# A change to a kernel

A Trainium2 kernel in raw Bass. Each change is traced through the code before it is run; then its result is given, and at the end why.

## The inputs

The reference program's inputs, by name, type and shape:

~~~text
x: float32 [2, 64, 1024]
ctx_4096: float32 [2, 1024, 1024]
L0_xattn_x1_scale: float32 [1]
L0_xattn_x1_zp: float32 [1]
L0_xattn_x2_scale: float32 [1]
L0_xattn_x2_zp: float32 [1]
L0_attn_Wq: float32 [1024, 1024]
L0_attn_Wk: float32 [256, 1024]
L0_attn_Wv: float32 [256, 1024]
L0_attn_Wo: float32 [1024, 1024]
L0_ffn_qweight: int8 [1024, 1024]
L0_ffn_scales: float32 [1024]
L0_ffn_bias: float32 [1024]
L0_ffn_lora_A: float32 [16, 1024]
L0_ffn_lora_B: float32 [1024, 16]
~~~

## The kernel

This version passes the check below. Parts that the changes do not touch are left out, as marked.

~~~python
import struct
from contextlib import ExitStack
import concourse.bass as bass
from concourse import mybir
P = 128
B, T, E = 2, 64, 1024
KT = E // P
HALF = 512
HKV, DH = 8, 32
A, R = 2, 4
G = 4
LORA_R = 16
LORA_SCALE = 2.0
EPS = 1e-5
GROUPS, TG = 4, 32
KEYS = [TG, 2 * TG]
HIGH_BYTE = 0x64
BF16_ONE = 0x3F80
HALF_BASE = 1024.0
HALF_FILL = struct.unpack("<f", bytes([0, HIGH_BYTE, 0, HIGH_BYTE]))[0]
WIDEN = [(0, slice(0, 4)), (0, slice(4, 8)), (1, slice(0, 4)), (1, slice(4, 8))]
FILLS = [(0, 4), (4, 4), (8, 4), (12, 4)]
UNITS = B * KT
# ... lines 24 to 30 left out
ALU = mybir.AluOpType
ACT = mybir.ActivationFunctionType
AX = mybir.AxisListType
PIECES = [(0, 2), (2, 2), (4, 4)]
LAST_PIECES = [slice(0, HALF), slice(HALF, E)]
QUARTER = HALF // 2
OUT_PIECES = [(0, HALF // 2), (HALF // 2, HALF), (HALF + HALF // 2, HALF // 2)]
A_COLS = 2 * LORA_R
WO_PIECES = [(0, 2 * P), (2 * P, 4 * P), (6 * P, 2 * P)]
WO_PAD = 16
def unit(b, k):
    return k * B + b
C_ID, C_COS, C_SIN = 0, P, P + DH
C_ALL = P + 2 * DH
X_PAR, X_ID, X_MASK = E, E + 4, E + 4 + P // 2
X_ALL = X_MASK + T // 2
S1, S2, Z1, Z2 = range(4)
def build(nc, x, ctx_in, ctx_last, consts, wk_in, wv_in, wq_in, wo_in, qwT, aT, bT, bias, scales, out):
    with ExitStack() as es:
        def sb(name, shape, dt):
            return es.enter_context(nc.sbuf_tensor(name, shape, dt))
        def sem(name):
            return es.enter_context(nc.semaphore(name))
        def at(name, address, shape, dt):
            return nc.alloc_sbuf_tensor_at(name, shape, dt, offset=address)
        banks = es.enter_context(nc.psum_tensor("bank", [P, 8 * HALF], F32))
        bank = [banks[:, i * HALF:(i + 1) * HALF] for i in range(8)]
        raw = sb("raw", [P, UNITS * E], F32)
        raw_at = nc.sbuf_base - 4 * UNITS * E
        turned = sb("turned", [P, 4 * E], F32)
        turned_at = nc.sbuf_base - 16 * E
        ctxq = sb("ctxq", [P, UNITS * E], F16)
        ctx_bytes = ctxq[:, :].bitcast(U8).rearrange("p (n two) -> p n two", two=2)
        wq = sb("wq", [P, 2, KT, HALF], F32)
        wq_at = nc.sbuf_base - 4 * KT * E
        wk = sb("wk", [P, KT, R * A * DH], F32)
        wv = sb("wv", [P, KT, R * A * DH], F32)
        cst = sb("cst", [P, C_ALL], F32)
        sc = sb("sc", [P, 9], F32)
        z_u8 = sb("z_u8", [P, 1], U8)
        x_row = sb("x_row", [P, X_ALL], F32)
        xs, par = x_row[:, 0:E], x_row[:, X_PAR:X_ID]
        identb, mask = x_row[:, X_ID:X_MASK].bitcast(BF16), x_row[:, X_MASK:X_ALL].bitcast(BF16)
        x0r = sb("x0r", [P, E], F32)
        x1 = sb("x1", [P, E], F32)
        x1c = sb("x1c", [P, E], F32)
        nrm = sb("nrm", [P, E], F32)
        nT = sb("nT", [P, KT, P], F32)
        y_u8 = sb("y_u8", [P, E], U8)
        warmb = sb("warmb", [P, HALF], BF16)
        q1 = sb("q1", [P, E], BF16)
        q1T = sb("q1T", [P, KT, P], BF16)
# ... lines 83 to 88 left out
        sqsum = sb("sqsum", [P, 3], F32)
        rs = sb("rs", [P, 3, 5], F32)
        rot_tab = sb("rot_tab", [P, 2 * DH], F32)
        rowsum = sb("rowsum", [P, 2], F32)
        warm = sb("warm", [P, 1], F32)
        kr = sb("kr", [P, A * R * DH], F32)
        v2 = sb("v2", [P, A * R * DH], F32)
        kT = sb("kT", [P, 2, A * R * TG], F32)
# ... lines 97 to 117 left out
        att = ctxq[:, :].bitcast(F32)
        sS, eS = (att[:, c0:c0 + 2048].rearrange("p (a r h b k) -> p a r h b k", a=A, r=R, h=2, b=B)
                  for c0 in (0, 2048))
        pT = att[:, 4096:6144].rearrange("p (a r h q) -> p a r h q", a=A, r=R, h=2)
        qr = att[:, 6144:7168]
        rot = att[:, 7168:8192]
        qT = turned[:, 0:E].rearrange("p (a r q) -> p a r q", a=A, r=R)
        x1T = turned[:, 2 * E:3 * E].rearrange("p (k t) -> p k t", k=KT)
        cT = turned[:, E:2 * E].rearrange("p (k t) -> p k t", k=KT)
        base = turned[:, 2 * E:3 * E]
        outs = att[:, 0:E]
        sq_out = rot
        ident = cst[:, C_ID:C_ID + P]
        cos, sin = rot_tab[:, 0:DH], rot_tab[:, DH:2 * DH]
        XT = [None, [bank[0], bank[1]], [bank[2], bank[3], bank[4]]]
        MTP = bank[6]
        XP = [bank[0], bank[1]]
        QP, KP, VP = [bank[6], bank[7]], bank[7], bank[1]
        SCO = [bank[2], bank[3], bank[4], bank[5]]
        score_banks = banks[:, 2 * HALF:6 * HALF].rearrange("p (b h n) -> p b h n", b=B, h=2)
        PTP = [[bank[0], bank[6]], [bank[2], bank[4]]]
        CTP = [[bank[1], bank[0]], [bank[3], bank[5]]]
        WOP = [bank[0], bank[6], bank[7]]
        FFP = [bank[5], bank[7], bank[1]]
        LDP = bank[0]
        LUP = [bank[6], bank[2]]
        s_cst, s_x = sem("ident_ready"), sem("x_params_ident_and_mask_loaded")
        s_tabs = sem("rotary_loaded")
        s_ctx = [sem(f"ctx{c}_loaded") for c in range(KT - 1 + len(LAST_PIECES))]
        s_wq = [sem(f"wq{c}_loaded") for c in range(4)]
        s_wk, s_wv = [sem(f"wk{c}_loaded") for c in range(2)], sem("wv_loaded")
        s_wo = [sem(f"wo{c}_loaded") for c in range(4)]
        s_qw, s_scl, s_bia = sem("qw_loaded"), sem("scales_loaded"), sem("bias_loaded")
        s_aT, s_bT = sem("aT_loaded"), sem("bT_loaded")
        s_out = sem("out_stored")
        s_warm = sem("warm_ready")
        s_wb = sem("keep_warm_operand_ready")
# ... lines 155 to 160 left out
        s_nw = sem("newton_step")
# ... lines 162 to 173 left out
        s_mean = sem("mean_ready")
        s_psum = sem("first_sums_added")
        s_nt = sem("turned")
        s_x1T = sem("x1_turned_in_sbuf")
        s_nT = sem("nT_ready")
        s_sq = sem("squares_summed")
        s_tab = sem("rotation_tables_ready")
        s_q = sem("q_done")
        s_k = sem("k_done")
        s_v = sem("v_done")
        s_v2 = sem("v2_ready")
        s_rp = sem("rotation_products")
        s_rk = sem("rotated")
        s_qT = sem("qT_ready")
        s_kTo, s_kTp = sem("keys_of_own_group_turned"), sem("keys_of_group_ahead_copied")
        s_z = sem("masked_exponentials_zeroed")
        s_pe = sem("even_probabilities_ready")
        s_s = sem("scores_done")
        s_max = sem("rowmax_ready")
        s_sub = sem("scores_shifted")
        s_exp = sem("exp_ready")
        s_pt = sem("exp_transposed")
        s_pT = sem("pT_ready")
        s_c = sem("attention_done")
        s_sum = sem("rowsum_ready")
# ... lines 199 to 213 left out
        def halves():
            return [(h, slice(h * HALF, (h + 1) * HALF)) for h in range(2)]
        def ctx_words(b, k, cols):
            if k < KT - 1:
                return raw[:, unit(b, k) * E + cols.start:unit(b, k) * E + cols.stop]
            half0 = cols.start - cols.start % HALF
            at0 = unit(0, k) * E + B * half0 + b * HALF + cols.start - half0
            width = cols.stop - cols.start
            return raw[:, at0:at0 + width]
        def scores_of(h, a):
            n = KEYS[h]
            return score_banks[:, :, h, a * R * n:(a + 1) * R * n].rearrange("p b (r k) -> p b r k", r=R)
        def of_parity(tile, h, a):
            return tile[:, a, :, h, :, 0:KEYS[h]].rearrange("p r b k -> p b r k")
        def attention(a, b):
            return (cT[:, 4 * a:4 * a + 4, b * T:(b + 1) * T].rearrange("p i (h t) -> p i h t", h=2),
                    CTP[a][b][:, 0:2 * P].rearrange("p (h i t) -> p i h t", h=2, i=G))
        def ffn_out(j):
            at0 = A_COLS if j == 0 else 0
            return FFP[j][:, at0:at0 + OUT_PIECES[j][1]]
        def wide(piece):
            h, ks = piece
            cols = slice(h * HALF, (h + 1) * HALF)
            return qwf[:, ks, cols], qw8[:, ks, cols]
        def fill(engine, c):
            u0, n = FILLS[c]
            words = ctxq[:, u0 * E:(u0 + n) * E].bitcast(F32)
            engine.memset(words, HALF_FILL).then_inc(s_fill[c], 1)
        @block.sync
        def _(sp):
            sp.dma_start(x_row[:, :], x).then_inc(s_x, 16)
            raw_v = raw[:, :].rearrange("p (k b n) -> p k b n", k=KT, b=B)
            last_words = raw[:, B * (KT - 1) * E:]
            for k in range(KT - 1):
                sp.dma_start(raw_v[:, k], ctx_in[k]).then_inc(s_ctx[k], 16)
            for j, cols in enumerate(LAST_PIECES):
                c0, c1 = B * cols.start, B * cols.stop
                sp.dma_start(last_words[:, c0:c1], ctx_last[:, c0:c1]).then_inc(s_ctx[KT - 1 + j], 16)
            for c in range(2):
                ks = slice(4 * c, 4 * c + 4)
                sp.dma_start(wk[:, ks, :], wk_in[:, ks, :]).then_inc(s_wk[c], 16)
            sp.dma_start(cst[:, P:C_ALL], consts).then_inc(s_tabs, 16)
            for c in range(4):
                h, kk = divmod(c, 2)
                ks = slice(4 * kk, 4 * kk + 4)
                sp.dma_start(wq[:, h, ks, :], wq_in[c]).then_inc(s_wq[c], 16)
                if c == 0:
                    sp.dma_start(aTs[:, :, :], aT.rearrange("p (k n) -> p k n", k=KT)).then_inc(s_aT, 16)
                    sp.dma_start(bTs[:, :], bT).then_inc(s_bT, 16)
                if c == 2:
                    sp.dma_start(wv[:, :, :], wv_in).then_inc(s_wv, 16)
            sp.wait_ge(s_u8, B * (KT - 1) + len(LAST_PIECES))
            sp.wait_ge(s_u8a, 1 + 2 * len(LAST_PIECES))
            for c in range(4):
                sp.dma_start(wo[:, 2 * c:2 * c + 2, :], wo_in[c]).then_inc(s_wo[c], 16)
            sp.dma_start(qw_words, qwT.rearrange("(k p) n -> p k n", p=P)).then_inc(s_qw, 16)
            sp.dma_start(bia, bias.partition_broadcast(P)).then_inc(s_bia, 16)
            sp.dma_start(scl, scales.partition_broadcast(P)).then_inc(s_scl, 16)
            for j, (at0, n) in enumerate(OUT_PIECES):
                sp.wait_ge(s_fin, j + 1)
                sp.dma_start(out[:, at0:at0 + n], outs[:, at0:at0 + n]).then_inc(s_out, 16)
            sp.wait_ge(s_out, 16 * len(OUT_PIECES))
        @block.scalar
        def _(act):
            def deviation(i):
                act.wait_ge(s_var, i + 1)
                nc.scalar.activation(rs[:, i, 1:2], rs[:, i, 0:1], ACT.Sqrt).then_inc(s_sd, 1)
            def squares(i):
                if i == 1:
                    act.wait_ge(s_mean, 1)
                    nc.scalar.activation(sq_out, x1[:, :], ACT.Square, bias=mean1,
                                         accum_out=sqsum[:, i:i + 1]).then_inc(s_sq, 1)
                else:
                    act.wait_ge(s_x2, len(WO_PIECES))
                    nc.scalar.activation(sq_out, nrm[:, :], ACT.Square,
                                         accum_out=sqsum[:, i:i + 1]).then_inc(s_sq, 1)
            act.wait_ge(s_warm, 1)
            nc.scalar.activation(warm[:, :], warm[:, :], ACT.Sqrt).then_inc(s_warm, 1)
            act.wait_ge(s_x, 16)
            deviation(0)
            act.wait_ge(s_y, 1)
            nc.scalar.activation(q1[:, :], y_u8[:, :], ACT.Identity, bias=sc[:, 3:4],
                                 accum_out=rowsum[:, 0:1]).then_inc(s_q1, 1)
            act.wait_ge(s_q1t, 1)
            nc.scalar.activation(q1T[:, :, :], XT[1][0][:, :].bitcast(BF16), ACT.Copy).then_inc(s_q1T, 1)
            nc.scalar.activation(ident, identb, ACT.Copy).then_inc(s_cst, 1)
            act.wait_ge(s_fill[3], 1)
            def quantise_second(k, cols):
                u = unit(1, k)
                nc.scalar.activation(ctx_bytes[:, u * E:(u + 1) * E, 0][:, cols], ctx_words(1, k, cols),
                                     ACT.Identity, scale=sc[:, 1:2], bias=par[:, Z2:Z2 + 1]).then_inc(s_u8a, 1)
            act.wait_ge(s_ctx[KT - 2], 16)
            quantise_second(KT - 2, LAST_PIECES[0])
            for j, cols in enumerate(LAST_PIECES):
                act.wait_ge(s_ctx[KT - 1 + j], 16)
                for c0 in (cols.start, cols.start + QUARTER):
                    quantise_second(KT - 1, slice(c0, c0 + QUARTER))
            for j, done in enumerate((1, 3)):
                act.wait_ge(s_nt, done)
                nc.scalar.activation(x1T[:, 4 * j:4 * j + 4, :], XT[1][j][:, :], ACT.Copy).then_inc(s_x1T, 1)
            squares(1)
            deviation(1)
            nc.scalar.activation(warm[:, :], warm[:, :], ACT.Exp).then_inc(s_warm, 1)
            act.wait_ge(s_kTo, 1)
            for g in (1, 3):
                nc.scalar.activation(kT[g * TG:(g + 1) * TG, 0, :], kT[(g - 1) * TG:g * TG, 1, :],
                                     ACT.Copy).then_inc(s_kTp, 1)
            def exponent(a, h):
                act.wait_ge(s_sub, 2 * a + 2 - h)
                nc.scalar.activation(of_parity(eS, h, a), of_parity(sS, h, a), ACT.Exp,
                                     scale=float(DH) ** -0.5).then_inc(s_exp, 1)
            def take_pT(a, h):
                act.wait_ge(s_pt, 2 * a + 2 - h)
                nc.scalar.activation(pT[:, a, :, h, :], PTP[a][h][:, :].rearrange("p (r q) -> p r q", r=R),
                                     ACT.Copy).then_inc(s_pT, 1)
            def take_attention(a, b):
                act.wait_ge(s_c, a + 1)
                nc.scalar.activation(*attention(a, b), ACT.Copy).then_inc(s_cT, 1)
            def take_values():
                act.wait_ge(s_v, 1)
                act.wait_ge(s_nw, 8)
                nc.scalar.activation(v2[:, :], VP[:, 0:2 * P], ACT.Copy, scale=rs[:, 1, 4:5]).then_inc(s_v2, 1)
            def sum_wo(n, k):
                act.wait_ge(s_wo[k // 2], 16)
                if n >= 2:
                    act.wait_ge(s_ws, n - 1)
                nc.scalar.activation(unused[n % 2], wo[:, k, :], ACT.Copy,
                                     accum_out=wo_sum[:, k:k + 1]).then_inc(s_ws, 1)
            exponent(0, 1)
            exponent(0, 0)
            sum_wo(0, 0)
            take_pT(0, 1)
            sum_wo(1, 1)
            sum_wo(2, 2)
            take_values()
            take_pT(0, 0)
            take_attention(0, 0)
            take_attention(0, 1)
            sum_wo(3, 4)
            exponent(1, 1)
            exponent(1, 0)
            sum_wo(4, 5)
            take_pT(1, 1)
            take_pT(1, 0)
            take_attention(1, 0)
            nc.scalar.activation(warm[:, :], warm[:, :], ACT.Sqrt).then_inc(s_warm, 1)
            act.wait_ge(s_qw, 16)
            nc.scalar.activation(*wide(WIDEN[3]), ACT.Copy).then_inc(s_qwf, 1)
            for j, (at0, n) in enumerate(WO_PIECES):
                act.wait_ge(s_nt, len(PIECES) + j + 1)
                nc.scalar.activation(n_hi[:, at0 // P:(at0 + n) // P, :], XT[2][j][:, 0:n], ACT.Copy).then_inc(s_hi, 1)
            squares(2)
            act.wait_ge(s_ff, 1)
            nc.scalar.activation(dn4.rearrange("p (c n) -> p c n", c=4),
                                 FFP[0][:, 0:A_COLS].unsqueeze(1).to_broadcast([P, 4, A_COLS]),
                                 ACT.Copy).then_inc(s_dn, 1)
            deviation(2)
            act.wait_ge(s_ldT, 1)
            nc.scalar.activation(lora[:, :], LDP[:, 0:P], ACT.Copy, scale=LORA_SCALE).then_inc(s_lh, 1)
        @block.gpsimd
        def _(pool):
# ... lines 375 to 380 left out
            for a in range(A):
                nc.gpsimd.memset(eS[:, a, :, 0, :, TG:2 * TG], 0.0).then_inc(s_z, 1)
            pool.wait_ge(s_bT, 16)
            nc.gpsimd.tensor_copy(bF[:, :], bTs[:, :]).then_inc(s_bh, 1)
            pool.wait_ge(s_bh, 1)
            for q in (1, 3):
                rows = slice(q * P // 4, (q + 1) * P // 4)
                nc.gpsimd.tensor_tensor(bF[rows, :], bTs[rows, :], bF[rows, :], ALU.subtract).then_inc(s_bF, 1)
            pool.wait_ge(s_bF, 2)
            def divide_even(a):
                e4 = of_parity(eS, 0, a)
                pool.wait_ge(s_inv, 2 * a + 2)
                nc.gpsimd.tensor_tensor(e4, e4, rinv[:, a, 0].unsqueeze(3).to_broadcast([P, B, R, TG]),
                                        ALU.mult).then_inc(s_pe, 1)
# ... lines 395 to 406 left out
        def _(dve):
            nc.vector.memset(warm[:, :], 1.0).then_inc(s_warm, 1)
            fill(nc.vector, 0)
            def newton(i):
                dve.wait_ge(s_sd, i + 1)
                nc.vector.reciprocal(rs[:, i, 2:3], rs[:, i, 1:2]).then_inc(s_nw, 1)
                dve.wait_ge(s_nw, 4 * i + 1)
                nc.vector.scalar_tensor_tensor(out=rs[:, i, 3:4], in0=rs[:, i, 2:3], scalar=rs[:, i, 0:1],
                                               in1=rs[:, i, 2:3], op0=ALU.mult, op1=ALU.mult).then_inc(s_nw, 1)
                dve.wait_ge(s_nw, 4 * i + 2)
                nc.vector.tensor_scalar(rs[:, i, 3:4], rs[:, i, 3:4], -0.5, 1.5, ALU.mult, ALU.add).then_inc(s_nw, 1)
                dve.wait_ge(s_nw, 4 * i + 3)
                nc.vector.tensor_tensor(rs[:, i, 4:5], rs[:, i, 3:4], rs[:, i, 2:3], ALU.mult).then_inc(s_nw, 1)
                dve.wait_ge(s_nw, 4 * i + 4)
            def turn_and_centre():
                dve.wait_ge(s_x1, len(LAST_PIECES))
                nc.vector.tensor_scalar(mean1, psum[:, 1, 0:1], psum[:, 1, 1:2], -1.0 / E,
                                        ALU.add, ALU.mult).then_inc(s_mean, 1)
                dve.wait_ge(s_nt, 2)
                for j, (k, n) in enumerate(PIECES):
                    dve.wait_ge(s_x1T, 1 if j < 2 else 2)
                    nc.vector.scalar_tensor_tensor(out=nT[:, k:k + n, :], in0=MTP[:, 0:P].unsqueeze(1).to_broadcast([P, n, P]),
                                                   scalar=-1.0 / E, in1=x1T[:, k:k + n, :], op0=ALU.mult,
                                                   op1=ALU.add).then_inc(s_nT, 1)
            def x2_centred(j):
                at0, n = WO_PIECES[j]
                cols = slice(at0, at0 + n)
                skip = 1 if j == 0 else 0
                dve.wait_ge(s_o, j + 1)
                nc.vector.tensor_tensor(nrm[:, cols], WOP[j][:, skip:skip + n], x1c[:, cols], ALU.add).then_inc(s_x2, 1)
            def split_low(j):
                k, n = WO_PIECES[j][0] // P, WO_PIECES[j][1] // P
                dve.wait_ge(s_hi, j + 1)
                nc.vector.tensor_tensor(n_lo[:, k:k + n, :], XT[2][j][:, 0:n * P].rearrange("p (k t) -> p k t", k=n),
                                        n_hi[:, k:k + n, :], ALU.subtract).then_inc(s_lo, 1)
            def variance(i):
                dve.wait_ge(s_sq, i)
                nc.vector.tensor_scalar(rs[:, i, 0:1], sqsum[:, i:i + 1], 1.0 / E, EPS,
                                        ALU.mult, ALU.add).then_inc(s_var, 1)
# ... lines 446 to 450 left out
            dve.wait_ge(s_mv, 1)
            nc.vector.tensor_scalar(rs[:, 0, 0:1], mv[:, 1:2], EPS, None, ALU.add).then_inc(s_var, 1)
            nc.vector.reciprocal(sc[:, 0:2], par[:, S1:S2 + 1])
            nc.vector.tensor_copy(z_u8[:, :], par[:, Z1:Z1 + 1])
            nc.vector.tensor_tensor(sc[:, 2:3], par[:, S1:S1 + 1], par[:, S2:S2 + 1], ALU.mult)
            nc.vector.tensor_scalar(sc[:, 4:5], par[:, Z2:Z2 + 1], HALF_BASE, None, ALU.add).then_inc(s_sc, 1)
            dve.wait_ge(s_sc, 1)
            nc.vector.tensor_scalar(sc[:, 3:4], z_u8[:, :], -1.0, None, ALU.mult)
# ... lines 459 to 471 left out
            def quantise(b, k, cols):
                u = unit(b, k)
                to = ctx_bytes[:, u * E:(u + 1) * E, 0]
                nc.vector.tensor_scalar(to[:, cols], ctx_words(b, k, cols), sc[:, 1:2], par[:, Z2:Z2 + 1],
                                        ALU.mult, ALU.add).then_inc(s_u8, 1)
# ... lines 477 to 480 left out
            for k in range(KT - 1):
# ... lines 482 to 486 left out
                if k % 2 == 0:
                    dve.wait_ge(s_fill[k // 2], 1)
                for b in range(B if k < KT - 2 else 1):
                    quantise(b, k, slice(0, E))
            quantise(1, KT - 2, LAST_PIECES[1])
            for j, cols in enumerate(LAST_PIECES):
                dve.wait_ge(s_ctx[KT - 1 + j], 16)
                quantise(0, KT - 1, cols)
            dve.wait_ge(s_x0r, 1)
            for j, cols in enumerate(LAST_PIECES):
                dve.wait_ge(s_xp, j + 1)
                nc.vector.scalar_tensor_tensor(out=x1[:, cols], in0=XP[j][:, 0:cols.stop - cols.start], scalar=sc[:, 2:3],
                                               in1=x0r[:, cols], op0=ALU.mult, op1=ALU.add,
                                               accum_out=psum[:, 1, j:j + 1]).then_inc(s_x1, 1)
            turn_and_centre()
            variance(1)
            newton(1)
            dve.wait_ge(s_tabs, 16)
            nc.vector.tensor_scalar(rot_tab[:, :], cst[:, C_COS:C_COS + 2 * DH], rs[:, 1, 4:5], None,
                                    ALU.mult).then_inc(s_tab, 1)
            def rotate(n, src, dst, tmp, heads):
                s4 = src.rearrange("p (h d) -> p h d", d=DH)
                d3 = dst.rearrange("p (h d) -> p h d", d=DH)
                t3 = tmp.rearrange("p (h d) -> p h d", d=DH)
                hd = DH // 2
                nc.vector.tensor_tensor(d3, s4, cos.unsqueeze(1).to_broadcast([P, heads, DH]), ALU.mult)
                nc.vector.tensor_tensor(t3[:, :, 0:hd], s4[:, :, hd:DH],
                                        sin[:, 0:hd].unsqueeze(1).to_broadcast([P, heads, hd]), ALU.mult)
                nc.vector.tensor_tensor(t3[:, :, hd:DH], s4[:, :, 0:hd],
                                        sin[:, hd:DH].unsqueeze(1).to_broadcast([P, heads, hd]),
                                        ALU.mult).then_inc(s_rp, 1)
                dve.wait_ge(s_rp, n + 1)
                nc.vector.tensor_tensor(dst, dst, tmp, ALU.add).then_inc(s_rk, 1)
# ... lines 520 to 522 left out
            dve.wait_ge(s_rk, 1)
            nc.vector.transpose(kT[:, 1, :], kr[:, :]).then_inc(s_kTo, 1)
            def turn_queries(a):
                dve.wait_ge(s_rk, a + 2)
                nc.vector.transpose(qT[:, a].rearrange("p r q -> p (r q)"),
                                    qr[:, a * HALF:(a + 1) * HALF]).then_inc(s_qT, 1)
            dve.wait_ge(s_q, 1)
            rotate(1, QP[0][:, :], qr[:, 0:HALF], rot[:, 0:HALF], 16)
            turn_queries(0)
            def row_sum(k):
                dve.wait_ge(s_wo[k // 2], 16)
                nc.vector.tensor_reduce(wo_sum[:, k:k + 1], wo[:, k, :], AX.X, ALU.add).then_inc(s_wsv, 1)
            def shift(a, h):
                n = 2 * a + 2 - h
                dve.wait_ge(s_s, a + 1)
                s4, top = scores_of(h, a), rmax[:, a, h]
                nc.vector.tensor_reduce(top, s4, AX.X, ALU.max).then_inc(s_max, 1)
                dve.wait_ge(s_max, n)
                nc.vector.tensor_tensor(of_parity(sS, h, a), s4, top.unsqueeze(3).to_broadcast([P, B, R, KEYS[h]]),
                                        ALU.subtract).then_inc(s_sub, 1)
            def probabilities(a, h):
                n = 2 * a + 2 - h
                e4 = of_parity(eS, h, a)
                dve.wait_ge(s_exp, n)
                nc.vector.tensor_reduce(rsum[:, a, h], e4, AX.X, ALU.add).then_inc(s_sum, 1)
                dve.wait_ge(s_sum, n)
                nc.vector.reciprocal(rinv[:, a, h], rsum[:, a, h]).then_inc(s_inv, 1)
                if h == 1:
                    dve.wait_ge(s_inv, n)
                    nc.vector.tensor_tensor(e4, e4, rinv[:, a, h].unsqueeze(3).to_broadcast([P, B, R, KEYS[h]]),
                                            ALU.mult).then_inc(s_p, 1)
            shift(0, 1)
            shift(0, 0)
            probabilities(0, 1)
            probabilities(0, 0)
            dve.wait_ge(s_q, 2)
            rotate(2, QP[1][:, :], qr[:, HALF:E], rot[:, HALF:E], 16)
            turn_queries(1)
            row_sum(3)
            shift(1, 1)
            shift(1, 0)
            probabilities(1, 1)
            probabilities(1, 0)
            row_sum(6)
            row_sum(7)
            dve.wait_ge(s_c, 2)
            nc.vector.tensor_copy(*attention(1, 1)).then_inc(s_cTd, 1)
            dve.wait_ge(s_o, 1)
            nc.vector.tensor_scalar(mean[:, 2:3], WOP[0][:, 0:1], -1.0 / E, mean1,
                                    ALU.mult, ALU.add).then_inc(s_mean, 1)
            dve.wait_ge(s_mean, 2)
            nc.vector.tensor_scalar(x1c[:, :], x1[:, :], mean[:, 2:3], None, ALU.add).then_inc(s_x1c, 1)
            dve.wait_ge(s_x1c, 1)
            x2_centred(0)
            x2_centred(1)
            def residual(x2_pieces, c0, c1):
                dve.wait_ge(s_x2, x2_pieces)
                nc.vector.scalar_tensor_tensor(out=base[:, c0:c1], in0=nrm[:, c0:c1], scalar=mean[:, 2:3],
                                               in1=bia[:, c0:c1], op0=ALU.subtract, op1=ALU.add).then_inc(s_x2b, 1)
            split_low(0)
            dve.wait_ge(s_bia, 16)
# ... lines 584 to 594 left out
            def scaled(j):
                at0, n = OUT_PIECES[j]
                cols = slice(at0, at0 + n)
                dve.wait_ge(s_ff, j + 1)
                nc.vector.scalar_tensor_tensor(out=outs[:, cols], in0=ffn_out(j), scalar=rs[:, 2, 4:5],
                                               in1=scl[:, cols], op0=ALU.mult, op1=ALU.mult).then_inc(s_t, 1)
            def final(j):
                at0, n = OUT_PIECES[j]
                cols = slice(at0, at0 + n)
                dve.wait_ge(s_t, j + 1)
                dve.wait_ge(s_xl, 1 if at0 + n <= HALF else 2)
                nc.vector.tensor_tensor(outs[:, cols], outs[:, cols], base[:, cols], ALU.add).then_inc(s_fin, 1)
            def add_lora(h):
                cols = slice(h * HALF, (h + 1) * HALF)
                dve.wait_ge(s_x2b, h + 1)
                dve.wait_ge(s_lu, h + 1)
                nc.vector.scalar_tensor_tensor(out=base[:, cols], in0=LUP[h][:, :], scalar=rs[:, 2, 4:5],
                                               in1=base[:, cols], op0=ALU.mult, op1=ALU.add).then_inc(s_xl, 1)
# ... lines 613 to 621 left out
        def _(pe):
            def keep_warm(n, spare):
                for _ in range(n):
                    nc.tensor.matmul(spare[:, 0:HALF], warmb[:, 0:P], warmb[:, :], start=True, stop=True)
# ... lines 626 to 636 left out
            for k in range(KT):
                last = nc.tensor.transpose(q1p[:, k * P:(k + 1) * P], q1[:, k * P:(k + 1) * P], identb)
            last.then_inc(s_q1t, 1)
            keep_warm(WARM_B, bank[7])
            pe.wait_ge(s_q1T, 1)
            pe.wait_ge(s_parts, 2)
            def cross(k, j, c0, c1):
                at = c0 - LAST_PIECES[j].start
                for n, lhsT in enumerate((lambda toks: shift_parts[:, 0, :], lambda toks: shift_parts[:, 1, :],
                                          lambda toks: q1T[:, k, toks])):
                    for b in range(B):
                        toks = slice(b * T, (b + 1) * T)
                        at0 = unit(b, k) * E
                        last = nc.tensor.matmul(XP[j][toks, at:at + c1 - c0], lhsT(toks), ctxq[:, at0 + c0:at0 + c1],
                                                start=(k == 0 and n == 0),
                                                stop=(k == KT - 1 and n == 2 and c1 == LAST_PIECES[j].stop))
                return last
# ... lines 654 to 662 left out
            for j, cols in enumerate(LAST_PIECES):
                pe.wait_ge(s_u8, B * (KT - 1) + 1 + j)
                for q in range(2):
                    pe.wait_ge(s_u8a, 2 + 2 * j + q)
                    c0 = cols.start + q * QUARTER
                    last = cross(KT - 1, j, c0, c0 + QUARTER)
                last.then_inc(s_xp, 1)
            pe.wait_ge(s_cst, 1)
            def transpose_x1(j):
                pe.wait_ge(s_x1, j + 1)
                for m in range(4):
                    last = nc.tensor.transpose(XT[1][j][:, m * P:(m + 1) * P], x1[:, (4 * j + m) * P:(4 * j + m + 1) * P],
                                               ident)
                last.then_inc(s_nt, 1)
            def spread_sums(j):
                last = nc.tensor.matmul(MTP[:, 0:P], psum[:, 1, j:j + 1].to_broadcast([P, P]), ident,
                                        start=(j == 0), stop=(j == 1))
                if j == 1:
                    last.then_inc(s_nt, 1)
            def project(dst, weight, k0, k1):
                for k in range(k0, k1):
                    last = nc.tensor.matmul(dst, nT[:, k, :], weight(k), start=(k == 0), stop=(k == KT - 1))
                return last
            def queries(a, k0, k1):
                return project(QP[a][:, :], lambda k: wq[:, a, k, :], k0, k1)
            def values(k0, k1):
                return project(VP[:, 0:2 * P], lambda k: wv[:, k, :], k0, k1)
            def scores(a):
                for r in range(R):
                    for g in range(GROUPS):
                        h, rows = g % 2, slice(g * TG, (g + 1) * TG)
                        c0 = (a * R + r) * KEYS[h]
                        head = slice((a * R + r) * TG, (a * R + r + 1) * TG)
                        keys = kT[rows, :, head] if h == 1 else kT[rows, 1, head]
                        last = nc.tensor.matmul(SCO[g][:, c0:c0 + KEYS[h]], qT[rows, a, r, :], keys,
                                                start=False, stop=True, skip_group_check=True)
                last.then_inc(s_s, 1)
            def transpose_exp(a, h):
                if h == 1:
                    pe.wait_ge(s_p, a + 1)
                else:
                    pe.wait_ge(s_z, A)
                    pe.wait_ge(s_pe, a + 1)
                for r in range(R):
                    block = eS[:, a, r, h].rearrange("p b k -> p (b k)")
                    last = nc.tensor.transpose(PTP[a][h][:, r * P:(r + 1) * P], block, ident)
                last.then_inc(s_pt, 1)
            def attend(a):
                pe.wait_ge(s_pT, 2 * a + 2)
                for r in range(R):
                    head = slice(a * P + r * DH, a * P + (r + 1) * DH)
                    for b in range(B):
                        rows = slice(b * T, (b + 1) * T)
                        last = nc.tensor.matmul(CTP[a][b][r * DH:(r + 1) * DH, 0:2 * P], v2[rows, head],
                                                pT[rows, a, r].rearrange("p h q -> p (h q)"),
                                                start=True, stop=True, skip_group_check=True)
                last.then_inc(s_c, 1)
            def output(a, j, k0, k1):
                at0, n = WO_PIECES[j]
                row0 = WO_PAD + at0
                if j == 0:
                    pe.wait_ge(s_wsv, 1 + 2 * a)
                    pe.wait_ge(s_ws, 3 + 2 * a)
                    row0, n = row0 - 1, n + 1
                for i in range(k0, k1):
                    k = 4 * a + (0, 2, 1, 3)[i]
                    if a == 1 and j == 0 and i == 0:
                        pe.wait_ge(s_cT, 3)
                        pe.wait_ge(s_cTd, 1)
                    last = nc.tensor.matmul(WOP[j][:, 0:n], cT[:, k, :], wo_row[:, k, row0:row0 + n],
                                            start=(k == 0), stop=(k == KT - 1))
                if 4 * a + k1 == KT:
                    last.then_inc(s_o, 1)
            def transpose_x2(j):
                k, n = WO_PIECES[j][0] // P, WO_PIECES[j][1] // P
                pe.wait_ge(s_x2, j + 1)
                for m in range(n):
                    last = nc.tensor.transpose(XT[2][j][:, m * P:(m + 1) * P], nrm[:, (k + m) * P:(k + m + 1) * P],
                                               ident)
                last.then_inc(s_nt, 1)
            transpose_x1(0)
            spread_sums(0)
# ... lines 745 to 748 left out
            for j, (k, n) in enumerate(PIECES[0:2]):
                pe.wait_ge(s_nT, j + 1)
                project(KP[:, 0:2 * P], lambda k: wk[:, k, :], k, k + n)
            pe.wait_ge(s_wk[1], 16)
            pe.wait_ge(s_nT, 3)
            project(KP[:, 0:2 * P], lambda k: wk[:, k, :], 4, KT).then_inc(s_k, 1)
            pe.wait_ge(s_wq[0], 16)
            queries(0, 0, 4)
            pe.wait_ge(s_wq[1], 16)
            queries(0, 4, KT).then_inc(s_q, 1)
            pe.wait_ge(s_rk, 1)
            pe.wait_ge(s_wq[2], 16)
            queries(1, 0, 3)
            pe.wait_ge(s_wv, 16)
            values(0, 1)
            pe.wait_ge(s_kTp, 2)
            pe.wait_ge(s_qT, 1)
            scores(0)
            queries(1, 3, 4)
            pe.wait_ge(s_wq[3], 16)
            queries(1, 4, 6)
            values(1, 3)
            queries(1, 6, 7)
            transpose_exp(0, 1)
            queries(1, 7, KT).then_inc(s_q, 1)
            values(3, KT).then_inc(s_v, 1)
            transpose_exp(0, 0)
            pe.wait_ge(s_v2, 1)
            attend(0)
            pe.wait_ge(s_qT, 2)
            scores(1)
            pe.wait_ge(s_cT, 2)
            for c in range(2):
                pe.wait_ge(s_wo[c], 16)
            output(0, 1, 0, 4)
            output(0, 2, 0, 1)
            transpose_exp(1, 1)
            output(0, 2, 1, 3)
            transpose_exp(1, 0)
            output(0, 2, 3, 4)
            output(0, 0, 0, 1)
            attend(1)
            output(0, 0, 1, 4)
            for c in (2, 3):
                pe.wait_ge(s_wo[c], 16)
            output(1, 0, 0, 4)
            output(1, 1, 0, 4)
            transpose_x2(0)
            output(1, 2, 0, 2)
            transpose_x2(1)
            output(1, 2, 2, 4)
            def product(n, src, j, k0, k1):
                at0, cols = OUT_PIECES[j]
                first = at0 if j == 0 else at0 + A_COLS
                width = cols + A_COLS if j == 0 else cols
                for k in range(k0, k1):
                    last = nc.tensor.matmul(FFP[j][:, 0:width], src[:, k, :], qwa[:, k, first:first + width],
                                            start=(n == 0 and k == 0), stop=(n == 1 and k == KT - 1))
                if n == 1 and k1 == KT:
                    last.then_inc(s_ff, 1)
            pe.wait_ge(s_qwf, 4)
            pe.wait_ge(s_aF, 2)
# ... lines 811 to 821 left out
            pe.wait_ge(s_dn, 1)
            nc.tensor.transpose(LDP[:, 0:P], dn4, ident).then_inc(s_ldT, 1)
            product(0, n_hi, 1, 2, KT)
            pe.wait_ge(s_bF, 2)
            pe.wait_ge(s_lora, 1)
            for h, cols in halves():
                nc.tensor.matmul(LUP[h][:, :], lora[:, :], bF[:, cols], start=True, stop=True).then_inc(s_lu, 1)
            product(1, n_lo, 1, 0, KT)
            product(0, n_hi, 2, 0, KT)
            product(1, n_lo, 2, 0, KT)
def _rope_tables(np):
    f = np.float32
    inv = (f(1.0) / f(500000.0) ** (np.arange(0, DH, 2, dtype=f) / f(DH))).astype(f)
    wavelen = f(2.0 * np.pi) / inv
    ctx_len, hi, lo, factor = 2048, 4.0, 1.0, 32.0
    cut_lo, cut_hi = ctx_len / hi, ctx_len / lo
    base = np.where(wavelen > cut_hi, inv / f(factor), inv).astype(f)
    smooth = (f(ctx_len) / wavelen - f(lo)) / f(hi - lo)
    smoothed = (f(1.0) - smooth) * base / f(factor) + smooth * base
    medium = ~(wavelen < cut_hi) & ~(wavelen > cut_lo)
    inv = np.where(medium, smoothed, base).astype(f)
    ang = np.arange(T, dtype=f)[:, None] * inv[None, :]
    c, s = np.cos(ang).astype(f), np.sin(ang).astype(f)
    return np.concatenate([c, c], 1), np.concatenate([-s, s], 1)
def kernel(**inputs):
    import numpy as _np
    import concourse.bacc as _bacc
    from concourse import mybir as _mybir
    from concourse.bass_utils import run_bass_kernel_spmd as _run
    f = _np.float32
    cos, sin = _rope_tables(_np)
    mask = _np.where(_np.tril(_np.ones((TG, TG), bool)), f(0), f(-1e30)).astype(f)
    mask = _np.concatenate([_np.zeros_like(mask), mask], 1)
    consts = _np.concatenate([_np.tile(t, (B, 1)) for t in (cos, sin)], 1)
    mask = (_np.tile(mask, (GROUPS, 1)).view(_np.uint32) >> 16).astype(_np.uint16).view(f)
    ident = (_np.eye(P, dtype=_np.uint16) * _np.uint16(BF16_ONE)).view(f)
    def rows(n):
        return _np.asarray(inputs[n])
    params = _np.stack([_np.broadcast_to(rows("L0_xattn_" + n).reshape(1), (P,))
                        for n in ("x1_scale", "x2_scale", "x1_zp", "x2_zp")], 1)
    perm = _np.arange(E).reshape(A, R, G, DH).transpose(0, 2, 1, 3).reshape(-1)
    def by_tile(w):
        return w.reshape(KT, P, -1).transpose(1, 0, 2)
    by_k = rows("ctx_4096").reshape(B, KT, P, E).transpose(1, 2, 0, 3)
    arrays = {
        "x": _np.concatenate([rows("x").reshape(P, E), params, ident, mask], 1),
        "ctx": by_k[0:KT - 1],
        "ctx_last": _np.concatenate([by_k[KT - 1][:, :, cols].reshape(P, -1) for cols in LAST_PIECES], 1),
        "consts": consts,
        "wk": by_tile(rows("L0_attn_Wk").T),
        "wv": by_tile(rows("L0_attn_Wv").T),
        "wq": rows("L0_attn_Wq").T.reshape(2, 4, P, 2, HALF).transpose(3, 0, 2, 1, 4).reshape(4, P, 4, HALF),
        "wo": rows("L0_attn_Wo").T[perm].reshape(4, 2, P, E).transpose(0, 2, 1, 3),
        "qwT": _np.ascontiguousarray(rows("L0_ffn_qweight").T).view(_np.int32),
        "aT": rows("L0_ffn_lora_A").T.reshape(KT, P, LORA_R).transpose(1, 0, 2).reshape(P, KT * LORA_R),
        "bT": _np.tile(rows("L0_ffn_lora_B").T, (P // LORA_R, 1)),
        "bias": rows("L0_ffn_bias").reshape(E),
        "scales": rows("L0_ffn_scales").reshape(E),
    }
    arrays = {k + "_dram": _np.ascontiguousarray(v) for k, v in arrays.items()}
    nc = _bacc.Bacc("TRN2", target_bir_lowering=False, num_devices=1)
    args = [nc.dram_tensor(k, v.shape, _mybir.dt.from_np(v.dtype), kind="ExternalInput").ap()
            for k, v in arrays.items()]
    out = nc.dram_tensor("out_dram", (P, E), F32, kind="ExternalOutput").ap()
    build(nc, *args, out)
    r = _run(nc, [arrays], core_ids=[0])
    return r.results[0]["out_dram"].reshape(B, T, E)
~~~

## The check

Each version is built for the chip and then run in the instruction-level simulator with its race detector on. The run must end, and the outputs must be finite and agree with the reference within bounds. A version can fail by a data race, a semaphore race, a deadlock, NaN or inf, wrong values, a read of memory that it has not written, or a refusal by the build. The simulator fills memory that was never written with NaN and refuses most reads of bytes that still belong to an earlier tile. The race detector takes semaphore waits and drains, with what follows from them, as order. Queue order serves between TensorE's matmuls and transposes, except in the row-tile case below; on another engine it does not order a compute instruction's write after an earlier compute instruction's read, whatever the distance. It also counts as data races, when nothing orders them, two engines on one PSUM bank and 32-partition quadrant, reads included; two matmuls from different row tiles of one tiling mode into one bank and quadrant; and two Pool instructions in which different Q7 cores both read or both write the same 16 partitions, the cores being counted from each operand's start partition. A wait on an engine's compute instruction covers its earlier compute instructions. Most reads of SBUF or PSUM bytes last written under another tensor's name are refused, padding included.

## Change 1, to the kernel above

~~~diff
--- before.py
+++ after.py
@@ -40,12 +40,11 @@
 WO_PAD = 16
 def unit(b, k):
     return k * B + b
-C_ID, C_COS, C_SIN = 0, P, P + DH
-C_ALL = P + 2 * DH
 X_PAR, X_ID, X_MASK = E, E + 4, E + 4 + P // 2
-X_ALL = X_MASK + T // 2
+X_ROT = X_MASK + T // 2
+X_ALL = X_ROT + 2 * DH
 S1, S2, Z1, Z2 = range(4)
-def build(nc, x, ctx_in, ctx_last, consts, wk_in, wv_in, wq_in, wo_in, qwT, aT, bT, bias, scales, out):
+def build(nc, x, ctx_in, ctx_last, wk_in, wv_in, wq_in, wo_in, qwT, aT, bT, bias, scales, out):
     with ExitStack() as es:
         def sb(name, shape, dt):
             return es.enter_context(nc.sbuf_tensor(name, shape, dt))
@@ -65,12 +64,12 @@
         wq_at = nc.sbuf_base - 4 * KT * E
         wk = sb("wk", [P, KT, R * A * DH], F32)
         wv = sb("wv", [P, KT, R * A * DH], F32)
-        cst = sb("cst", [P, C_ALL], F32)
+        ident = sb("ident", [P, P], F32)[:, :]
         sc = sb("sc", [P, 9], F32)
         z_u8 = sb("z_u8", [P, 1], U8)
         x_row = sb("x_row", [P, X_ALL], F32)
         xs, par = x_row[:, 0:E], x_row[:, X_PAR:X_ID]
-        identb, mask = x_row[:, X_ID:X_MASK].bitcast(BF16), x_row[:, X_MASK:X_ALL].bitcast(BF16)
+        identb, mask = x_row[:, X_ID:X_MASK].bitcast(BF16), x_row[:, X_MASK:X_ROT].bitcast(BF16)
         x0r = sb("x0r", [P, E], F32)
         x1 = sb("x1", [P, E], F32)
         x1c = sb("x1c", [P, E], F32)
@@ -127,22 +126,20 @@
         base = turned[:, 2 * E:3 * E]
         outs = att[:, 0:E]
         sq_out = rot
-        ident = cst[:, C_ID:C_ID + P]
         cos, sin = rot_tab[:, 0:DH], rot_tab[:, DH:2 * DH]
         XT = [None, [bank[0], bank[1]], [bank[2], bank[3], bank[4]]]
         MTP = bank[6]
         XP = [bank[0], bank[1]]
-        QP, KP, VP = [bank[6], bank[7]], bank[7], bank[1]
+        QP, KP, VP = [bank[6], bank[7]], bank[7], [bank[1], bank[0]]
         SCO = [bank[2], bank[3], bank[4], bank[5]]
         score_banks = banks[:, 2 * HALF:6 * HALF].rearrange("p (b h n) -> p b h n", b=B, h=2)
-        PTP = [[bank[0], bank[6]], [bank[2], bank[4]]]
-        CTP = [[bank[1], bank[0]], [bank[3], bank[5]]]
+        PTP = [[bank[6], bank[6]], [bank[2], bank[4]]]
+        CTP = [[bank[1], bank[6]], [bank[3], bank[5]]]
         WOP = [bank[0], bank[6], bank[7]]
         FFP = [bank[5], bank[7], bank[1]]
         LDP = bank[0]
         LUP = [bank[6], bank[2]]
         s_cst, s_x = sem("ident_ready"), sem("x_params_ident_and_mask_loaded")
-        s_tabs = sem("rotary_loaded")
         s_ctx = [sem(f"ctx{c}_loaded") for c in range(KT - 1 + len(LAST_PIECES))]
         s_wq = [sem(f"wq{c}_loaded") for c in range(4)]
         s_wk, s_wv = [sem(f"wk{c}_loaded") for c in range(2)], sem("wv_loaded")
@@ -180,8 +177,8 @@
         s_tab = sem("rotation_tables_ready")
         s_q = sem("q_done")
         s_k = sem("k_done")
-        s_v = sem("v_done")
-        s_v2 = sem("v2_ready")
+        s_v = sem("v_half_done")
+        s_v2 = sem("v2_half_ready")
         s_rp = sem("rotation_products")
         s_rk = sem("rotated")
         s_qT = sem("qT_ready")
@@ -252,12 +249,11 @@
             for c in range(2):
                 ks = slice(4 * c, 4 * c + 4)
                 sp.dma_start(wk[:, ks, :], wk_in[:, ks, :]).then_inc(s_wk[c], 16)
-            sp.dma_start(cst[:, P:C_ALL], consts).then_inc(s_tabs, 16)
             for c in range(4):
                 h, kk = divmod(c, 2)
                 ks = slice(4 * kk, 4 * kk + 4)
                 sp.dma_start(wq[:, h, ks, :], wq_in[c]).then_inc(s_wq[c], 16)
-                if c == 0:
+                if c == 1:
                     sp.dma_start(aTs[:, :, :], aT.rearrange("p (k n) -> p k n", k=KT)).then_inc(s_aT, 16)
                     sp.dma_start(bTs[:, :], bT).then_inc(s_bT, 16)
                 if c == 2:
@@ -329,10 +325,11 @@
             def take_attention(a, b):
                 act.wait_ge(s_c, a + 1)
                 nc.scalar.activation(*attention(a, b), ACT.Copy).then_inc(s_cT, 1)
-            def take_values():
-                act.wait_ge(s_v, 1)
+            def take_values(a):
+                act.wait_ge(s_v, a + 1)
                 act.wait_ge(s_nw, 8)
-                nc.scalar.activation(v2[:, :], VP[:, 0:2 * P], ACT.Copy, scale=rs[:, 1, 4:5]).then_inc(s_v2, 1)
+                heads = slice(a * P, (a + 1) * P)
+                nc.scalar.activation(v2[:, heads], VP[a][:, 0:P], ACT.Copy, scale=rs[:, 1, 4:5]).then_inc(s_v2, 1)
             def sum_wo(n, k):
                 act.wait_ge(s_wo[k // 2], 16)
                 if n >= 2:
@@ -342,16 +339,17 @@
             exponent(0, 1)
             exponent(0, 0)
             sum_wo(0, 0)
+            sum_wo(1, 1)
             take_pT(0, 1)
-            sum_wo(1, 1)
+            take_values(0)
+            take_pT(0, 0)
             sum_wo(2, 2)
-            take_values()
-            take_pT(0, 0)
             take_attention(0, 0)
             take_attention(0, 1)
-            sum_wo(3, 4)
+            take_values(1)
             exponent(1, 1)
             exponent(1, 0)
+            sum_wo(3, 4)
             sum_wo(4, 5)
             take_pT(1, 1)
             take_pT(1, 0)
@@ -501,8 +499,7 @@
             turn_and_centre()
             variance(1)
             newton(1)
-            dve.wait_ge(s_tabs, 16)
-            nc.vector.tensor_scalar(rot_tab[:, :], cst[:, C_COS:C_COS + 2 * DH], rs[:, 1, 4:5], None,
+            nc.vector.tensor_scalar(rot_tab[:, :], x_row[:, X_ROT:X_ALL], rs[:, 1, 4:5], None,
                                     ALU.mult).then_inc(s_tab, 1)
             def rotate(n, src, dst, tmp, heads):
                 s4 = src.rearrange("p (h d) -> p h d", d=DH)
@@ -558,11 +555,11 @@
             dve.wait_ge(s_q, 2)
             rotate(2, QP[1][:, :], qr[:, HALF:E], rot[:, HALF:E], 16)
             turn_queries(1)
-            row_sum(3)
             shift(1, 1)
             shift(1, 0)
             probabilities(1, 1)
             probabilities(1, 0)
+            row_sum(3)
             row_sum(6)
             row_sum(7)
             dve.wait_ge(s_c, 2)
@@ -685,17 +682,19 @@
                 return last
             def queries(a, k0, k1):
                 return project(QP[a][:, :], lambda k: wq[:, a, k, :], k0, k1)
-            def values(k0, k1):
-                return project(VP[:, 0:2 * P], lambda k: wv[:, k, :], k0, k1)
+            def values(a, k0, k1):
+                heads = slice(a * P, (a + 1) * P)
+                return project(VP[a][:, 0:P], lambda k: wv[:, k, heads], k0, k1)
             def scores(a):
                 for r in range(R):
-                    for g in range(GROUPS):
-                        h, rows = g % 2, slice(g * TG, (g + 1) * TG)
-                        c0 = (a * R + r) * KEYS[h]
-                        head = slice((a * R + r) * TG, (a * R + r + 1) * TG)
-                        keys = kT[rows, :, head] if h == 1 else kT[rows, 1, head]
-                        last = nc.tensor.matmul(SCO[g][:, c0:c0 + KEYS[h]], qT[rows, a, r, :], keys,
-                                                start=False, stop=True, skip_group_check=True)
+                    head = slice((a * R + r) * TG, (a * R + r + 1) * TG)
+                    for half in (slice(0, P // 2), slice(P // 2, P)):
+                        for g in range(GROUPS):
+                            h, rows = g % 2, slice(g * TG, (g + 1) * TG)
+                            c0 = (a * R + r) * KEYS[h]
+                            keys = kT[rows, :, head] if h == 1 else kT[rows, 1, head]
+                            last = nc.tensor.matmul(SCO[g][half, c0:c0 + KEYS[h]], qT[rows, a, r, half], keys,
+                                                    start=False, stop=True, skip_group_check=True)
                 last.then_inc(s_s, 1)
             def transpose_exp(a, h):
                 if h == 1:
@@ -708,6 +707,8 @@
                     last = nc.tensor.transpose(PTP[a][h][:, r * P:(r + 1) * P], block, ident)
                 last.then_inc(s_pt, 1)
             def attend(a):
+                if a == 0:
+                    pe.wait_ge(s_v2, 1)
                 pe.wait_ge(s_pT, 2 * a + 2)
                 for r in range(R):
                     head = slice(a * P + r * DH, a * P + (r + 1) * DH)
@@ -760,20 +761,18 @@
             pe.wait_ge(s_wq[2], 16)
             queries(1, 0, 3)
             pe.wait_ge(s_wv, 16)
-            values(0, 1)
+            values(0, 0, 4)
             pe.wait_ge(s_kTp, 2)
             pe.wait_ge(s_qT, 1)
             scores(0)
             queries(1, 3, 4)
             pe.wait_ge(s_wq[3], 16)
-            queries(1, 4, 6)
-            values(1, 3)
-            queries(1, 6, 7)
+            queries(1, 4, KT).then_inc(s_q, 1)
             transpose_exp(0, 1)
-            queries(1, 7, KT).then_inc(s_q, 1)
-            values(3, KT).then_inc(s_v, 1)
+            values(0, 4, KT).then_inc(s_v, 1)
+            pe.wait_ge(s_pT, 1)
             transpose_exp(0, 0)
-            pe.wait_ge(s_v2, 1)
+            values(1, 0, KT).then_inc(s_v, 1)
             attend(0)
             pe.wait_ge(s_qT, 2)
             scores(1)
@@ -786,6 +785,7 @@
             output(0, 2, 1, 3)
             transpose_exp(1, 0)
             output(0, 2, 3, 4)
+            pe.wait_ge(s_v2, 2)
             output(0, 0, 0, 1)
             attend(1)
             output(0, 0, 1, 4)
@@ -852,7 +852,7 @@
     cos, sin = _rope_tables(_np)
     mask = _np.where(_np.tril(_np.ones((TG, TG), bool)), f(0), f(-1e30)).astype(f)
     mask = _np.concatenate([_np.zeros_like(mask), mask], 1)
-    consts = _np.concatenate([_np.tile(t, (B, 1)) for t in (cos, sin)], 1)
+    rotary = _np.concatenate([_np.tile(t, (B, 1)) for t in (cos, sin)], 1)
     mask = (_np.tile(mask, (GROUPS, 1)).view(_np.uint32) >> 16).astype(_np.uint16).view(f)
     ident = (_np.eye(P, dtype=_np.uint16) * _np.uint16(BF16_ONE)).view(f)
     def rows(n):
@@ -864,10 +864,9 @@
         return w.reshape(KT, P, -1).transpose(1, 0, 2)
     by_k = rows("ctx_4096").reshape(B, KT, P, E).transpose(1, 2, 0, 3)
     arrays = {
-        "x": _np.concatenate([rows("x").reshape(P, E), params, ident, mask], 1),
+        "x": _np.concatenate([rows("x").reshape(P, E), params, ident, mask, rotary], 1),
         "ctx": by_k[0:KT - 1],
         "ctx_last": _np.concatenate([by_k[KT - 1][:, :, cols].reshape(P, -1) for cols in LAST_PIECES], 1),
-        "consts": consts,
         "wk": by_tile(rows("L0_attn_Wk").T),
         "wv": by_tile(rows("L0_attn_Wv").T),
         "wq": rows("L0_attn_Wq").T.reshape(2, 4, P, 2, HALF).transpose(3, 0, 2, 1, 4).reshape(4, P, 4, HALF),
~~~

### Trace

1. Hunks in order.
   - Constants: `C_*` go, `X_ROT` comes in, and `X_ALL` grows by `2 * DH`. `build` loses `consts`.
   - `cst` becomes `ident` [P, P], and `mask` ends at `X_ROT`.
   - `VP` is now `[bank[1], bank[0]]`. `PTP[0]` is bank 6 twice. `CTP[0][1]` moves from bank 0 to bank 6. `s_tabs` goes.
   - `s_v` and `s_v2` count halves.
   - The sync queue loses the consts DMA, and the aT/bT loads move from after wq chunk 0 to after chunk 1.
   - ACT: `take_values(a)` comes in, and the order of `sum_wo`, `take_pT` and `take_values` changes.
   - DVE: `rot_tab` is built from `x_row`, and `row_sum(3)` moves after `probabilities(1, 0)`.
   - PE: `values(a, k0, k1)`, `scores` by 64-partition halves, new waits on `s_v2` and `s_pT`, and reordered queries.
   - Host: `rotary` is appended to `x`.

2. Layout of `x_row`. `X_PAR` = 1024, `X_ID` = 1028, `X_MASK` = 1092, `X_ROT` = 1124, `X_ALL` = 1188. The host row is 1024 + 4 + 64 + 32 + 64 = 1188 words, in the order x, params, ident, mask, rotary. `mask` is 32 words, or 64 bf16, equal to `2 * TG`. `rotary` is [64, 32] cos and sin tiled twice, giving [128, 64]. Shapes and order agree. SBUF loses 64 words in `cst` and gains 64 in `x_row`, so the total is unchanged. `wq_at`, `raw_at` and `turned_at` are taken before these tensors.

3. Does DVE read the tables after their DMA? The removed wait was `dve.wait_ge(s_tabs, 16)`. ACT does `act.wait_ge(s_x, 16)` before all three deviations. `newton(1)` has `dve.wait_ge(s_sd, i + 1)`, i.e. 2, which follows that ACT wait. One DMA now carries tables and x together, so its full 16 covers the tables. No printed line overwrites `x_row`. The read is ordered by `s_sd`.

4. Arguments. The `arrays` keys after the removal are x, ctx, ctx_last, wk, wv, wq, wo, qwT, aT, bT, bias, scales, which matches the new signature. `ident` is an AP from `sb(...)[:, :]`, written by ACT from `identb` with `s_cst`; PE waits `s_cst` before using it. The late aT/bT loads still have their own semaphores: `pool.wait_ge(s_bT, 16)` is printed, while the `s_aT` wait is in left-out lines.

5. Bank 1 as `VP[0]`. `values(0, 0, 4)` starts the group at k=0. Earlier readers of bank 1 are the DVE `x1` step and the ACT copy of `XT[1][1]`. PE waited `s_nT` 3, whose DVE producer waited `s_x1T` 2. Between the two parts of the group, PE writes banks 2 to 5 (scores), 7 (queries) and 6 (transposes). None clears bank 1's bits. `values(0, 4, KT)` ends it with `s_v` = 1. `take_values(0)` reads it, and `attend(0)` writes `CTP[0][0]` = bank 1 only after `pe.wait_ge(s_v2, 1)`.

6. Between MTP and LUP[0], bank 6 now serves QP[0], PTP[0][1], PTP[0][0], CTP[0][1] and WOP[1].
   - `transpose_exp(0, 1)` waits `s_p` 1, after DVE's `rotate(1, ...)` read.
   - Could `transpose_exp(0, 0)` overwrite while ACT reads h=1? `pe.wait_ge(s_pT, 1)` stands directly before it.
   - `attend(0)` waits `s_pT` 2, so the h=0 copy is done before `CTP[0][1]` is written.
   - `output(0, 1, 0, 4)` follows `pe.wait_ge(s_cT, 2)`, which covers both attention copies.
   Each reuse has its wait.

7. Bank 0 as `VP[1]`. The earlier readers, `XP[0]` by DVE and `XT[1][0]` by ACT, are covered by `s_nT`. `values(1, 0, KT)` raises `s_v` to 2, and `take_values(1)` reads it and raises `s_v2` to 2. `output(0, 0, 0, 1)` writes bank 0 after `pe.wait_ge(s_v2, 2)`. `attend(1)` reads `v2[:, 128:256]` later than that wait. `attend(0)` reads only columns 0 to 127.

8. Scores. For r=0, a=0, g=0: rows 0:32, q columns 0:64, output `SCO[0][0:64, 0:32]`; the second half goes to partitions 64:128. The last is r=3, half 64:128, g=3, keys 64 wide: c0 = 3*64 = 192 for a=0, and (4+3)*64 = 448 for a=1, ending at 512, within one bank. The column start 64 is one of the 0/32/64/96 starts that the Trainium skill's TensorE page, "TensorE: Matmul & The Clock Gate", names for tiles. Each bank g receives only row tile g, so no two row tiles share a bank and quadrant. `start=False` adds where bits are set, as before, since nothing clears them between halves. The mask preload is in left-out lines. The one increment sits on the last matmul; that page says matmuls complete in program order, so it covers both halves.

9. Deadlock over the reordered queues?
   - PE: scores(0), queries to `s_q` 2, `transpose_exp(0, 1)`, `s_v` 1, wait `s_pT` 1. ACT reaches `take_pT(0, 1)` after `exponent(0, *)` and sums 0 and 1, which wait only on `s_wo[0]`.
   - ACT next does `take_values(0)` (`s_v` 1, already issued by PE), then `take_pT(0, 0)` (`s_pt` 2).
   - PE's transpose for it needs `s_z` and `s_pe` from Pool, of which `s_pe` depends on DVE's `s_inv` 2. DVE reaches that in `probabilities(0, 0)` before it waits on `s_q` 2.
   - PE issues `s_v` 2, then `attend(0)` with `s_v2` 1 and `s_pT` 2. ACT copies attention, then `take_values(1)` with `s_v` 2 already raised.
   - `exponent(1, *)` needs `s_sub` from shifts after scores(1), which PE issues after `s_qT` 2 and before `s_cT` 2. No loop.

10. `row_sum(3)` later: PE waits `s_wsv` 1 at `output(0, 0, 0, 1)`, after `transpose_exp(1, 0)`. DVE reaches `row_sum(3)` after `probabilities(1, 0)`, which needs only ACT's exponentials. DVE's `s_c` 2 wait comes after it. `s_ws` 3 is raised by sum 2, before `take_attention(0, 0)`. For a=1 the counts are `s_wsv` 3 and `s_ws` 5: DVE gives rows 3, 6, 7, and ACT gives 0, 1, 2, 4, 5. All eight sums exist before use.

11. `sum_wo(1, 1)` no longer stands behind `take_pT(0, 1)`'s `s_pt` wait. It writes `unused[1]`, whose address is in left-out lines. Could those bytes still be read? `unused[0]` was already written at this point, with scores(0) done via `s_sub`. The printed lines show no conflict. `unused[1]`'s own reuse at n=3 waits `s_ws` 2, which is sum 1.

12. Semaphore counts: both `s_v` increments are PE's, and both `s_v2` increments are ACT's, in queue order, so a wait for 1 can be met only by the first. `s_q` is unchanged in number. Later banks are checked: `PTP[1]` on 2 and 4 waits `s_p` or `s_pe` after both shifts, and `CTP[1]` on 3 and 5 follows `s_pT` 4.

13. Weighing: the riskiest new access is bank 6 reused for both transposes and then the second attention output, closed by `pe.wait_ge(s_pT, 1)`, `s_pT` 2 and `s_cT` 2. Next is bank 0 between `VP[1]` and `WOP[0]`, closed by `pe.wait_ge(s_v2, 2)`. What remains open is only the unseen placement of `unused`. No fault follows from the printed lines, so a pass is expected.

Verdict before the run: it passes the check (chance of passing: 87 in 100).

### Result

The version passed the check. It also gave the right result on a Trainium2 chip.

## Why change 1 passed

A near version failed with a data race:

~~~text
PsumBankConflict: PSUM bank conflict (core 0): Activation READ(bank) and the earlier PE WRITE(bank) both use PSUM bank 1, partitions 0-31, and nothing orders them: the earlier instruction is PE instruction #220 and engine Activation is only synchronized with PE instructions through #208.
Prior Instruction I-696 :  PE Matmult out=[dt.float32@bank_set+896:[[4096, 128], [1, 128]]] in=[dt.float32@wv_set+1920:[[2048, 128], [1, 128]], dt.float32@nT_set+896:[[1024, 128], [1, 128]]] start_tensor_calc=False stop_tensor_calc=True tile_size=(128, 128) tile_position=(0, 0)  update:S[v_half_done]++1
[cut]
~~~

From that version to this one:

~~~diff
--- before.py
+++ after.py
@@ -131,9 +131,9 @@
         MTP = bank[6]
         XP = [bank[0], bank[1]]
-        QP, KP, VP = [bank[6], bank[7]], bank[7], bank[1][:, HALF // 2:HALF]
+        QP, KP, VP = [bank[6], bank[7]], bank[7], [bank[1], bank[0]]
         SCO = [bank[2], bank[3], bank[4], bank[5]]
         score_banks = banks[:, 2 * HALF:6 * HALF].rearrange("p (b h n) -> p b h n", b=B, h=2)
-        PTP = [[bank[0], bank[6]], [bank[2], bank[4]]]
-        CTP = [[bank[1], bank[0]], [bank[3], bank[5]]]
+        PTP = [[bank[6], bank[6]], [bank[2], bank[4]]]
+        CTP = [[bank[1], bank[6]], [bank[3], bank[5]]]
         WOP = [bank[0], bank[6], bank[7]]
         FFP = [bank[5], bank[7], bank[1]]
@@ -330,5 +330,5 @@
                 act.wait_ge(s_nw, 8)
                 heads = slice(a * P, (a + 1) * P)
-                nc.scalar.activation(v2[:, heads], VP[:, heads], ACT.Copy, scale=rs[:, 1, 4:5]).then_inc(s_v2, 1)
+                nc.scalar.activation(v2[:, heads], VP[a][:, 0:P], ACT.Copy, scale=rs[:, 1, 4:5]).then_inc(s_v2, 1)
             def sum_wo(n, k):
                 act.wait_ge(s_wo[k // 2], 16)
@@ -685,5 +685,5 @@
             def values(a, k0, k1):
                 heads = slice(a * P, (a + 1) * P)
-                return project(VP[:, heads], lambda k: wv[:, k, heads], k0, k1)
+                return project(VP[a][:, 0:P], lambda k: wv[:, k, heads], k0, k1)
             def scores(a):
                 for r in range(R):
@@ -708,5 +708,6 @@
                 last.then_inc(s_pt, 1)
             def attend(a):
-                pe.wait_ge(s_v2, a + 1)
+                if a == 0:
+                    pe.wait_ge(s_v2, 1)
                 pe.wait_ge(s_pT, 2 * a + 2)
                 for r in range(R):
@@ -770,4 +771,5 @@
             transpose_exp(0, 1)
             values(0, 4, KT).then_inc(s_v, 1)
+            pe.wait_ge(s_pT, 1)
             transpose_exp(0, 0)
             values(1, 0, KT).then_inc(s_v, 1)
@@ -784,4 +786,5 @@
             transpose_exp(1, 0)
             output(0, 2, 3, 4)
+            pe.wait_ge(s_v2, 2)
             output(0, 0, 0, 1)
             attend(1)
~~~

The easiest place to break is ACT's copy of the first value half while PE computes the second. PE raises `s_v` to 1, waits `s_pT` 1, then issues `values(1, 0, KT)`. ACT may still be in `take_values(0)`, because PE waits for `s_v2` only later. What keeps this right is `VP` as `[bank[1], bank[0]]`: the copy reads bank 1 and the matmuls write bank 0.

The near version had `VP` as one slice of bank 1. Its message names a matmul at `bank_set+896`, which is 512 + 384: bank 1, second half of the values. The operand `wv_set+1920` is 7 * 256 + 128, so this is the last matmul of `values(1, 0, KT)`. The printed part of the message does not name the ACT instruction, but its counts fit `take_values(0)`: the four transposes of `transpose_exp(0, 0)` and the eight matmuls of `values(1, 0, KT)` lead from #208 to #220, so #208 is the last matmul of `values(0, 4, KT)`, whose `s_v` that copy waits on. Disjoint columns did not help. The deciding rule, in the message and the Trainium skill's PSUM page alike, goes by bank and 32-partition quadrant, reads included.

Using bank 0 for values moves `PTP[0][0]` and `CTP[0][1]` to bank 6. There `pe.wait_ge(s_pT, 1)` holds the second transpose until ACT has copied the first. `pe.wait_ge(s_v2, 2)` holds `output(0, 0, 0, 1)` off bank 0 until `take_values(1)` has read it. No run shown here has the new banks without these two waits.

The trace in hindsight. The forecast was right. Steps 5, 6 and 7 decided it: they follow banks 1, 6 and 0 and close each reuse with a wait. The trace did not say that `values(1, 0, KT)` can run during `take_values(0)`, so the bank split, the line the near version lacked, is present in steps 5 and 7 but not named as the protection. Steps 4, 8 and 11 leaned on left-out lines for the `s_aT` wait, the mask preload and the address of `unused`; the pass shows no race there in the simulator, and the chip run gave the right result.

To carry over. When one PSUM result is split into halves so that one engine drains the first while TensorE computes the second, check that the halves lie in different banks or different 32-partition quadrants, since disjoint columns of one bank and quadrant still collide. Then follow every tile displaced by the new bank and find the wait that guards its reuse.
